# A change to a kernel

A Trainium2 kernel in raw Bass. Each change is traced through the code before it is run; then its result is given, and at the end why.

## The inputs

From the reference program:

~~~python
kernel_name = 'mk_xattn_ffn_d2_seqx_r8_b5cb1b'
~~~

The reference program's inputs, by name, type and shape:

~~~text
x: float32 [4, 512, 128]
ctx_1024: float32 [4, 77, 128]
mask_Bx1xSxS2_ik1: int32 [4, 1, 512, 77]
L0_xattn_W_q: float32 [128, 128]
L0_xattn_b_q: float32 [128]
L0_xattn_W_k: float32 [128, 128]
L0_xattn_b_k: float32 [128]
L0_xattn_W_v: float32 [128, 128]
L0_xattn_b_v: float32 [128]
L0_xattn_W_o: float32 [128, 128]
L0_xattn_b_o: float32 [128]
L0_ffn_ln1_g: float32 [128]
L0_ffn_ln1_b: float32 [128]
L0_ffn_ln2_g: float32 [128]
L0_ffn_ln2_b: float32 [128]
L0_ffn_wq: float32 [128, 128]
L0_ffn_bq: float32 [128]
L0_ffn_wk: float32 [128, 128]
L0_ffn_bk: float32 [128]
L0_ffn_wv: float32 [128, 128]
L0_ffn_bv: float32 [128]
L0_ffn_wo: float32 [128, 128]
L0_ffn_bo: float32 [128]
L0_ffn_gate_w: float32 [128, 8]
L0_ffn_gate_b: float32 [8]
L0_ffn_w1: float32 [8, 128, 512]
L0_ffn_b1: float32 [8, 512]
L0_ffn_w2: float32 [8, 512, 128]
L0_ffn_b2: float32 [8, 128]
L1_xattn_Wq: float32 [128, 128]
L1_xattn_bq: float32 [128]
L1_xattn_Wkv: float32 [128, 256]
L1_xattn_bkv: float32 [256]
L1_xattn_Wo: float32 [128, 128]
L1_xattn_bo: float32 [128]
L1_ffn_w_router: float32 [128]
L1_ffn_W1: float32 [128, 512]
L1_ffn_b1: float32 [512]
L1_ffn_W2: float32 [512, 128]
L1_ffn_b2: float32 [128]
~~~

## The kernel

This version passes the check below. Parts that the changes do not touch are left out, as marked.

~~~python
from contextlib import ExitStack
import concourse.bass as bass
from concourse import mybir
F32 = mybir.dt.float32
BF16 = mybir.dt.bfloat16
I32 = mybir.dt.int32
ALU = mybir.AluOpType
ACT = mybir.ActivationFunctionType
AX = mybir.AxisListType
B, S, D, SC = 4, 512, 128, 77
H = 16
DK = D // H
P = 128
NT = S // P
G, HG = 4, 4
NE, F = 8, 512
NF = F // P
TOPK = S // 2
EPS = 1e-5
PROD = 9 * DK
ALIBI = 6
CORNER = S - (S - SC) - 1
BIG = 2.0 ** 60
QSCALE = DK ** -0.5
MAXROW = P - 3
SCP = 96
W_NAMES = ["q0", "k0", "v0", "o0", "q1", "k1", "v1", "o1", "q2", "k2", "v2", "o2"]
C_NAMES = ["bq0", "bk0", "bq1", "bk1", "bq2", "bk2", "g1", "c1", "g2", "c2"]
R_NAMES = ["bv0", "bo0", "bv1", "bo1", "bv2", "bo2", "fb2", "router"]
RING = 3
NPROBS = [8, 4]
LEAD = 8
KINDS = {
    "load": (None, [("sp", 2.0)], []),
    "ctx": ("act_took", [("pe", 0.2), ("act", 0.3)], ["load"]),
    "mask": ("act_took", [("dve", 0.4), ("pe", 0.4), ("act", 0.5)], ["load"]),
    "z": ("act_took", [("pe", 0.9), ("act", 0.5)], ["norm"]),
    "q": ("act_took", [("pe", 1.0), ("act", 0.5)], ["z"]),
    "k": ("act_took", [("pe", 1.0), ("act", 0.5)], ["z"]),
    "rows": ("act_took", [("pe", 0.5), ("act", 0.5), ("dma", 2.5)], ["parts"]),
    "o": ("act_took", [("pe", 0.9), ("act", 0.5)], ["heads"]),
    "hot": ("act_took", [("pe", 0.5), ("act", 0.5)], ["logit"]),
    "ctxkv": ("dve_took", [("pe", 0.4), ("dve", 0.4)], ["ctx"]),
    "v": ("dve_took", [("pe", 0.9), ("dve", 0.9)], ["z"]),
    "heads": ("dve_took", [("pe", 0.9), ("dve", 0.5)], ["strips"]),
    "attn": ("dve_took", [("pe", 0.9), ("dve", 0.6)], ["o"]),
    "logit": ("dve_took", [("pe", 0.4), ("dve", 1.0)], ["z"]),
    "bias": ("dve_took", [("pe", 0.4), ("dve", 0.6)], ["hot"]),
    "rank": ("dve_took", [("pe", 0.9), ("dve", 6.0)], ["score"]),
    "max": ("max_taken", [("pe", 0.25), ("dve", 0.6)], ["split", "ctxsplit"]),
    "exp": ("probs", [("pe", 0.25), ("act", 0.48)], ["rows"]),
    "up": ("mid", [("pe", 0.9), ("act", 0.6)], ["z"]),
    "fup": ("mid", [("pe", 0.9), ("act", 0.6)], ["z"]),
    "split": (None, [("dve", 2.2), ("dma", 8.0)], ["q", "k"]),
    "ctxsplit": (None, [("dve", 0.8), ("dma", 8.0)], ["ctxkv"]),
    "parts": (None, [("dve", 0.6)], ["max"]),
    "pv": (None, [("pe", 0.8)], ["exp"]),
    "strips": (None, [("act", 0.5)], ["pv"]),
    "stats": (None, [("dve", 1.9), ("pool", 1.0)], ["attn", "acc", "load", "norm"]),
    "norm": (None, [("dve", 0.9)], ["stats"]),
    "residual": (None, [("pool", 1.0)], []),
    "base": (None, [("dve", 0.6)], []),
    "down": (None, [("pe", 0.9)], ["up", "fup"]),
    "acc": (None, [("dve", 1.0)], ["down"]),
    "score": (None, [("dve", 2.0), ("act", 1.5)], ["norm"]),
    "sum": (None, [("dve", 1.2)], ["down", "score"]),
    "out": (None, [("dve", 1.1)], ["sum"]),
}
USES_RING = {k for k, kind in KINDS.items() if kind[0]}
class Step:
    def __init__(self, st, kind, a=0, x=0):
        self.st, self.kind, self.a, self.x = st, kind, a, x
        self.n, self.bank, self.freed = 0, None, None
def attention_steps(st, a):
    steps, groups = [], G
    per = HG * NT if a == 1 else NT
    exps = HG * NT if a == 1 else HG
    emitted = 0
    def add(kind, x=0):
        steps.append(Step(st, kind, a, x))
    def take(n):
        nonlocal emitted
        for _ in range(n):
            if emitted < groups * per:
                add("max", emitted)
            emitted += 1
            if a == 1:
                if emitted % per == 0 and emitted <= groups * per:
                    add("parts", emitted // per - 1)
                if emitted % per == 3 and per < emitted < (groups + 1) * per:
                    add("rows", emitted // per - 1)
    if a == 1:
        take(per + LEAD)
    else:
        take(groups * per)
        add("parts")
        add("rows")
    total = groups * exps
    for e in range(total + 12):
        if e < total:
            add("exp", e)
            if a == 1:
                take(1)
        if e >= 5 and (e - 5) % HG == 0 and (e - 5) // HG < total // HG:
            k = (e - 5) // HG
            add("pv", k)
            if (k + 1) % (exps // HG) == 0:
                add("strips", (k + 1) // (exps // HG) - 1)
        if e >= exps + 4 and (e - exps - 4) % exps == 3 and (e - exps - 4) // exps < groups:
            add("heads", (e - exps - 4) // exps)
    have = {s.x for s in steps if s.kind == "heads"}
    for g in range(groups):
        if g not in have:
            add("heads", g)
    add("o")
    add("attn")
    return steps
def stream_steps(st):
    steps = []
    def add(kind, a=0, x=0):
        steps.append(Step(st, kind, a, x))
    if st == 0:
        add("load")
        add("ctx")
        add("mask")
        add("ctxkv")
        add("stats", 0)
        add("ctxsplit")
        add("norm", 0)
        add("residual", 0)
        add("z", 0)
        add("q", 0)
        add("split", 0, 0)
        steps += attention_steps(0, 0)
        add("stats", 1)
        add("norm", 1)
        add("stats", 2)
        add("residual", 1)
        add("norm", 2)
        add("z", 1)
        add("q", 1)
        add("k", 1)
        add("v", 1)
        add("split", 1, 0)
        add("split", 1, 1)
        steps += attention_steps(0, 1)
    else:
        add("load")
        add("stats", 0)
        add("base")
        add("norm", 0)
        add("z", 0)
        add("ctx")
        add("logit")
        add("up", 0, (0, 0))
        add("up", 0, (0, 1))
        add("hot")
        add("ctxkv")
        add("bias")
        add("ctxsplit")
        tiles = [(e, f) for e in range(NE) for f in range(NF)]
        for n, (e, f) in enumerate(tiles):
            if n + 2 < len(tiles):
                add("up", 0, tiles[n + 2])
            add("down", 0, (e, f))
            if f == NF - 1:
                add("acc", 0, e)
        add("stats", 1)
        add("residual", 2)
        add("norm", 1)
        add("z", 2)
        add("q", 2)
        add("split", 2, 0)
        steps += attention_steps(1, 2)
        add("stats", 2)
        add("norm", 2)
        add("z", 3)
        add("score")
        add("fup", 0, 0)
        add("fup", 0, 1)
        add("rank")
        for f in range(NF):
            if f + 2 < NF:
                add("fup", 0, f + 2)
            add("down", 1, (0, f))
        add("sum")
        add("out")
    seen = {}
    for s in steps:
        key = KINDS[s.kind][0] or s.kind
        s.n = seen.get(key, 0)
        seen[key] = s.n + 1
    ring = [s for s in steps if s.kind in USES_RING]
    for u, s in enumerate(ring):
        s.bank = u % RING
        if u >= RING:
            before = ring[u - RING]
            s.freed = (KINDS[before.kind][0], before.n + 1)
        else:
            before = [b for v, b in enumerate(ring) if v % RING == s.bank][-1]
            s.freed = (KINDS[before.kind][0], 0)
    return steps, seen
STEPS, TOTAL = zip(*[stream_steps(st) for st in range(2)])
def merged():
    free = {}
    done = [{}, {}]
    bank_free = [{}, {}]
    at, order = [0, 0], []
    starts = {}
    def start(q):
        ready = [done[q.st].get(k, 0.0) for k in KINDS[q.kind][2]]
        if q.kind == "exp" and q.a == 1:
            ready = [starts.get(("rows", q.x // (HG * NT)), 0.0)]
        if q.bank is not None:
            ready.append(bank_free[q.st].get(q.bank, 0.0))
        engine = KINDS[q.kind][1][0][0]
        return max([free.get(engine, 0.0)] + ready)
    while any(at[st] < len(STEPS[st]) for st in range(2)):
        ways = [(start(STEPS[st][at[st]]), at[st] / len(STEPS[st]), st) for st in range(2) if at[st] < len(STEPS[st])]
        when, _, st = min(ways)
        q = STEPS[st][at[st]]
        at[st] += 1
        order.append(q)
        for engine, us in KINDS[q.kind][1]:
            when = when if engine == "dma" else max(when, free.get(engine, 0.0))
            when += us
            if engine != "dma":
                free[engine] = when
        done[st][q.kind] = when
        if q.kind == "rows" and q.a == 1:
            starts["rows", q.x] = when
        if q.bank is not None:
            bank_free[st][q.bank] = when
    return order
def find(st, kind, a=None, x=None):
    return next(s for s in STEPS[st] if s.kind == kind and a in (None, s.a) and x in (None, s.x))
def build(nc, t):
    ctx = ExitStack()
    def sb(name, shape, dt=F32):
        return ctx.enter_context(nc.sbuf_tensor(name, shape, dt))
    def bank(name):
        return ctx.enter_context(nc.psum_tensor(name, [P, 512], F32))
    def sem(name):
        return ctx.enter_context(nc.semaphore(name))
    with ctx:
        w_sb = sb("w_sb", [P, len(W_NAMES), D])
        W = {n: w_sb[:, k, :] for k, n in enumerate(W_NAMES)}
        c_sb = sb("c_sb", [P, len(C_NAMES)])
        C = {n: c_sb[:, k:k + 1] for k, n in enumerate(C_NAMES)}
        qbias = sb("qbias", [P, 3])
        r_sb = sb("r_sb", [P, len(R_NAMES), D])
        R = {n: r_sb[:, k, :] for k, n in enumerate(R_NAMES)}
        gate_w = sb("gate_w", [P, NE])
        gate_b = sb("gate_b", [P, NE])
        w1 = sb("w1", [P, NE, F])
        b1 = sb("b1", [P, NE, NF])
        w2 = sb("w2", [P, NE, NF, D])
        b2 = sb("b2", [NE, D])
        fw1 = sb("fw1", [P, F])
        fb1 = sb("fb1", [P, NF])
        fw2 = sb("fw2", [P, NF, D])
        ident = sb("ident", [P, P])
        identb = sb("identb", [P, P], BF16)
        eye4 = sb("eye4", [SC, HG, SC], BF16)
        lower = sb("lower", [P, P])
        falling = sb("falling", [P, NE])
        halfneg = sb("halfneg", [P, NT])
        slopes = sb("slopes", [SC, 3, H, SC], BF16)
        corner = sb("corner", [SC, P], BF16)
        x0 = sb("x0", [P, NT, D])
        x1 = sb("x1", [P, NT, D])
        u1 = sb("u1", [P, NT, D])
        y = sb("y", [P, NT, D])
        x2 = sb("x2", [P, NT, D])
        x3 = sb("x3", [P, NT, D])
        mask_in = sb("mask_in", [P, NT, SC], I32)
        mask_neg = sb("mask_neg", [P, NT, SC], BF16)
        maskT = sb("maskT", [SCP, S], BF16)
        logit = sb("logit", [P, NT, NE])
        top = sb("top", [P, NT])
        hot = sb("hot", [P, NT, NE])
        pick = sb("pick", [P, NT, NE])
        hotT = sb("hotT", [NE, S])
        score = sb("score", [P, NT])
        junk = sb("junk", [P, S])
        counts = sb("counts", [P, NT, 3])
        rank = sb("rank", [P, NT])
        esig = sb("esig", [P, NT])
        weight = sb("weight", [P, NT])
        kp = sb("kp", [P, 3, S], BF16)
        qst01 = sb("qst01", [P, H, S], BF16)
        qst = [qst01, qst01, sb("qst2", [P, H, S], BF16)]
        kst = [sb("kst0", [P, H, SCP], BF16), sb("kst1", [P, H, S], BF16), sb("kst2", [P, H, SCP], BF16)]
        vx = [sb("vx0", [SCP, 1, H, 32]), sb("vx1", [P, NT, H, 32]), sb("vx2", [SCP, 1, H, 32])]
        class Stream:
            def __init__(self, st):
                def own(name, shape, dt=F32):
                    return sb(f"{name}_{st}", shape, dt)
                self.z = own("z", [P, NT, D])
                self.zT = own("zT", [P, S])
                self.res = own("res", [P, NT, D])
                self.stats = own("stats", [P, NT, 6])
                self.meanvar = own("meanvar", [P, NT, 2])
                self.vareps = own("vareps", [P, NT])
                self.rstd = own("rstd", [P, NT])
                self.lin = own("lin", [P, S])
                self.rest = own("rest", [P, S])
                self.qp = own("qp", [P, 3, S], BF16)
                self.ctx_in = own("ctx_in", [SC, D])
                self.ctxT = own("ctxT", [P, SC])
                self.kc = own("kc", [P, SC])
                self.kcr = own("kcr", [P, SC])
                self.kcp = own("kcp", [P, 3, SC], BF16)
                self.negmax = own("negmax", [P, NT, H])
                self.negrest = own("negrest", [P, NT, H])
                self.negp = own("negp", [P, NT, 3, H], BF16)
                self.mT = own("mT", [3 * H, S], BF16)
                self.probs = own("probs", [P, NPROBS[st], S])
                self.strips = self.lin
                self.rden = own("rden", [P, NT, HG])
                self.ring = [bank(f"ring{st}_{k}") for k in range(RING)]
                self.acc = bank(f"acc{st}")
        streams = [Stream(0), Stream(1)]
        mid = streams[1].probs
        counted = {
            "sync": "x_loaded ctx_loaded mask_loaded kctx_filled q_filled k_filled rows_filled stored",
            "tensor": "for_act for_dve max_scores scores for_mid pv_done down_done",
            "scalar": "act_took probs mid strips_ready sig_ready",
            "vector": "dve_took max_taken mask_num var_ready z_ready split_done kctx_parts kctx_lin max_parts "
                      "base_ready acc_done score_ready weight_ready summed out_ready",
            "gpsimd": "rstd_ready res_ready",
        }
        batch_counts = [{
            "x_loaded": 16 * (1 - st), "ctx_loaded": 16, "mask_loaded": 16 * (1 - st), "kctx_filled": 16 * 9,
            "stored": 16 * st, "q_filled": 16 * 9 * (2 - st), "k_filled": 16 * 9 * (1 - st),
            "rows_filled": 16 * sum(q.kind == "rows" for q in STEPS[st]),
            "for_act": TOTAL[st]["act_took"], "for_dve": TOTAL[st]["dve_took"], "max_scores": TOTAL[st]["max_taken"],
            "scores": TOTAL[st]["probs"], "for_mid": TOTAL[st].get("mid", 0), "pv_done": TOTAL[st]["pv"],
            "down_done": TOTAL[st].get("down", 0), "strips_ready": G * (2 - st), "sig_ready": st,
            "mask_num": 1 - st, "var_ready": 3, "z_ready": 3, "split_done": TOTAL[st]["split"], "kctx_parts": 1,
            "kctx_lin": 1, "max_parts": TOTAL[st]["parts"], "base_ready": st, "acc_done": NE * st,
            "score_ready": st, "weight_ready": st, "summed": st, "out_ready": st,
            "rstd_ready": 3, "res_ready": TOTAL[st]["residual"],
            "act_took": TOTAL[st]["act_took"], "dve_took": TOTAL[st]["dve_took"], "max_taken": TOTAL[st]["max_taken"],
            "probs": TOTAL[st]["probs"], "mid": TOTAL[st].get("mid", 0),
        } for st in range(2)]
        signals = [{n: sem(f"{n}_{st}") for names in counted.values() for n in names.split()} for st in range(2)]
        sig0, sig1 = signals
        per_batch = {signals[st][n]: count for st in range(2) for n, count in batch_counts[st].items()}
        consts, consts2, ones, ones1, cleared, cleared1, padded, pool_chain, qbias_ready, dma_order = (
            sem(n) for n in ("consts", "consts2", "ones", "ones1", "cleared", "cleared1", "padded", "pool_chain",
                             "qbias_ready", "dma_order"))
        chains = [sem(f"dve_chain{k}") for k in range(3)]
        def start_at_one(eng, name):
            for st in range(2):
                for n in counted[name].split():
                    eng.sem_inc(signals[st][n], 1)
        def counter(eng):
            def at(semaphore, b, count):
                per = per_batch[semaphore]
                if isinstance(b, int):
                    return per * b + (1 + count)
                value = eng.alloc_register()
                eng.reg_add(value, eng.to_reg(per * b), 1 + count)
                return value
            return at
        def run(eng, body):
            for q in STEPS[0]:
                body(0, q, 0)
            with eng.Fori(0, B - 1) as j:
                for q in merged():
                    body(j + 1 if q.st == 0 else j, q, 1)
            for q in STEPS[1]:
                body(B - 1, q, 2)
        N_CONST, N_CONST2 = 7, 16
        block = ctx.enter_context(nc.Block())
        @block.sync
        def _(sp):
            start_at_one(sp, "sync")
            def constants():
                for dst, name in [(ident, "ident"), (halfneg, "halfneg"), (c_sb, "c"), (w_sb, "w"),
                                  (identb, "identb"), (eye4, "eye4")]:
                    sp.dma_start(dst[:], t[name]).then_inc(consts, 16)
                sp.dma_start(r_sb[:], t["r"].partition_broadcast(P)).then_inc(consts, 16)
                sp.wait_ge(cleared, 3)
                sp.dma_start(kst[0][MAXROW:P, :, 0:SC], t["kones"][:, :, 0:SC]).then_inc(ones, 16)
            def constants_of_later_steps():
                sp.wait_ge(cleared1, 3)
                sp.dma_start(kst[1][MAXROW:P], t["kones"]).then_inc(ones1, 16)
                sp.dma_start(kst[2][PROD:PROD + ALIBI, :, 0:SC], t["kalibi"]).then_inc(consts2, 16)
                sp.dma_start(kst[2][MAXROW:P, :, 0:SC], t["kones"][:, :, 0:SC]).then_inc(consts2, 16)
                sp.dma_start(qst[2][PROD:PROD + ALIBI], t["qalibi"]).then_inc(consts2, 16)
                sp.dma_start(gate_b[:], t["gate_b"].partition_broadcast(P)).then_inc(consts2, 16)
                for dst, name in [(slopes, "slopes"), (corner, "corner"), (fb1, "fb1"), (b1, "b1"), (b2, "b2"),
                                  (gate_w, "gate_w"), (lower, "lower"), (falling, "falling"), (w1, "w1"), (w2, "w2"),
                                  (fw1, "fw1"), (fw2, "fw2")]:
                    sp.dma_start(dst[:], t[name]).then_inc(consts2, 16)
            def spread(dst, parts, width, filled, is_query):
                for i3 in range(3):
                    for j3 in range(3):
                        row = (i3 * 3 + j3) * DK
                        to = dst[row:row + DK, :, 0:width]
                        sp.dma_start(to.rearrange("d h t -> d (h t)") if width == S else to,
                                     parts[:, i3 if is_query else j3, :]).then_inc(filled, 16)
            at = counter(sp)
            def body(b, q, section):
                st, v, sig = q.st, streams[q.st], signals[q.st]
                if q.kind == "load":
                    took = at(sig["for_act"], b, 0)
                    if st == 0:
                        masked, added = at(sig["mask_num"], b, 0), at(sig["res_ready"], b, 0)
                        sp.wait_ge(sig["mask_num"], masked)
                        sp.wait_ge(sig["res_ready"], added)
                    sp.wait_ge(sig["for_act"], took)
                    sp.sem_inc(dma_order, 1)
                    if st == 0:
                        sp.dma_start(x0[:], t["x"][bass.ds(b, 1)].rearrange("o (t p) d -> p (o t) d", p=P))\
                            .then_inc(sig0["x_loaded"], 16)
                    sp.dma_start(v.ctx_in[:], t["ctx"][bass.ds(b, 1)].rearrange("o k d -> (o k) d"))\
                        .then_inc(sig["ctx_loaded"], 16)
                    if st == 0:
                        sp.dma_start(mask_in[:], t["mask"][bass.ds(b, 1)].rearrange("o e (t p) k -> p (o e t) k", p=P))\
                            .then_inc(sig0["mask_loaded"], 16)
                    if section == 0:
                        constants()
                elif q.kind == "ctxsplit":
                    sp.wait_ge(sig["kctx_parts"], at(sig["kctx_parts"], b, 1))
                    spread(kst[2 * st], v.kcp, SC, sig["kctx_filled"], False)
                elif q.kind == "split":
# ... lines 430 to 432 left out
                    else:
                        spread(kst[1], kp, S, sig["k_filled"], False)
                elif q.kind == "rows":
                    nh, h0 = (HG, q.x * HG) if q.a == 1 else (H, 0)
                    sp.wait_ge(sig["act_took"], at(sig["act_took"], b, q.n + 1))
                    sp.dma_start(qst[q.a][MAXROW:P, h0:h0 + nh].rearrange("p h t -> p (h t)"),
                                 v.mT[0:3 * nh, :]).then_inc(sig["rows_filled"], 16)
                    if section == 0 and q.a == 0:
                        constants_of_later_steps()
                elif q.kind == "out":
# ... lines 443 to 449 left out
        def _(pool):
# ... lines 451 to 458 left out
            def body(b, q, section):
# ... lines 460 to 464 left out
                elif q.kind == "residual":
# ... lines 466 to 475 left out
                    nc.gpsimd.tensor_tensor(v.res[:], x[:], R[f"bo{q.a}"].unsqueeze(1).to_broadcast([P, NT, D]),
                                            ALU.add)\
                        .then_inc(sig["res_ready"], 1)
                    if section == 0 and q.a == 0:
                        pool.wait_ge(sig0["res_ready"], 1 + 1)
                        for k, clear in enumerate((kst[1][P // 2:P], kst[2][:], qst[2][P // 2:P])):
                            if k:
                                pool.wait_ge(cleared1, k)
# ... lines 484 to 487 left out
        def _(act):
# ... lines 489 to 493 left out
            def body(b, q, _):
                st, v, sig = q.st, streams[q.st], signals[q.st]
                if KINDS[q.kind][0] == "act_took":
                    src = v.ring[q.bank]
                    src_b = src[:, 0:256].bitcast(BF16)
# ... lines 499 to 501 left out
                    elif q.kind == "mask":
                        ins = nc.scalar.activation(maskT[0:SC], src_b[0:SC, :], ACT.Copy)
                    elif q.kind == "z" and (st, q.a) in ((0, 1), (1, 0)):
                        g, c = ("g1", "c1") if st == 0 else ("g2", "c2")
                        ins = nc.scalar.activation(v.zT[:], src[:], ACT.Identity, bias=C[c], scale=C[g])
                    elif q.kind in ("z", "o"):
                        ins = nc.scalar.activation(v.zT[:], src[:], ACT.Copy)
                    elif q.kind in ("q", "k"):
# ... lines 510 to 513 left out
                        else:
                            ins = nc.scalar.activation(v.lin[:], src[:], ACT.Identity, bias=C["bk1"])
                    elif q.kind == "rows":
                        nh = HG if q.a == 1 else H
                        rows = find(st, "parts", q.a, q.x).n
                        act.wait_ge(sig["rows_filled"], at(sig["rows_filled"], b, 16 * rows))
                        ins = nc.scalar.activation(v.mT[0:3 * nh, :], src_b[0:3 * nh, :], ACT.Copy)
                    elif q.kind == "hot":
                        ins = nc.scalar.activation(hotT[:], src[0:NE, :], ACT.Copy)
                    ins.then_inc(sig["act_took"], 1)
                elif q.kind == "exp":
                    rows = P if q.a == 1 else SCP
                    act.wait_ge(sig["scores"], at(sig["scores"], b, q.n + 1))
                    act.wait_ge(sig["pv_done"], at(sig["pv_done"], b, max(q.n - NPROBS[st] + HG, 0) // HG))
                    nc.scalar.activation(v.probs[0:rows, q.n % NPROBS[st]], v.ring[q.bank][0:rows, :], ACT.Exp)\
                        .then_inc(sig["probs"], 1)
                elif q.kind == "strips":
                    groups = G * (q.a if st == 0 else 0) + q.x
                    last = find(st, "pv", q.a, (q.x + 1) * (NT if q.a == 1 else 1) - 1)
                    act.wait_ge(sig["pv_done"], at(sig["pv_done"], b, last.n + 1))
                    before = [s for s in STEPS[st] if s.kind == "heads"]
                    act.wait_ge(sig["for_dve"], at(sig["for_dve"], b, before[groups - 1].n + 1 if groups else 0))
                    nc.scalar.activation(v.strips[:], v.acc[:], ACT.Copy).then_inc(sig["strips_ready"], 1)
                elif q.kind == "up":
                    act.wait_ge(sig["for_mid"], at(sig["for_mid"], b, q.n + 1))
                    act.wait_ge(sig1["down_done"], at(sig1["down_done"], b, max(q.n - NF + 1, 0)))
                    e, f = q.x
                    nc.scalar.activation(mid[:, f], v.ring[q.bank][:], ACT.Relu, bias=b1[:, e, f:f + 1])\
                        .then_inc(sig["mid"], 1)
                elif q.kind == "fup":
                    act.wait_ge(sig["for_mid"], at(sig["for_mid"], b, q.n + 1))
                    nc.scalar.activation(mid[:, q.x], v.ring[q.bank][:], ACT.Gelu_apprx_tanh, bias=fb1[:, q.x:q.x + 1])\
# ... lines 546 to 551 left out
        def _(pe):
# ... lines 553 to 557 left out
            def transposes(dst, src, eye):
                for k in range(NT):
                    ins = nc.tensor.transpose(dst[:, k * P:(k + 1) * P], src(k), eye)
                return ins
            at = counter(pe)
            def body(b, q, section):
                st, v, sig = q.st, streams[q.st], signals[q.st]
                if st == 1 and not waited[0]:
                    waited[0] = True
                    pe.wait_ge(consts2, 16 * N_CONST2)
# ... lines 568 to 580 left out
                elif q.kind == "mask":
                    pe.wait_ge(sig0["mask_num"], at(sig0["mask_num"], b, 1))
                    transposes(dst_b[0:SC], lambda k: mask_neg[:, k, :], identb[:]).then_inc(sig["for_act"], 1)
                elif q.kind == "z":
                    norm = [[0, 2], [0, None, 1, 2]][st][a]
                    pe.wait_ge(sig["z_ready"], at(sig["z_ready"], b, norm + 1))
                    transposes(dst, lambda k: v.z[:, k, :], ident[:]).then_inc(sig["for_act"], 1)
                elif q.kind in ("q", "k"):
                    pe.wait_ge(sig["act_took"], at(sig["act_took"], b, find(st, "z", a).n + 1))
                    nc.tensor.matmul(dst[:], W[f"{q.kind}{a}"], v.zT[:], start=True, stop=True)\
                        .then_inc(sig["for_act"], 1)
                elif q.kind == "v":
# ... lines 593 to 595 left out
                    ins.then_inc(sig["for_dve"], 1)
                elif q.kind == "max":
                    if section == 0 and x == 0:
                        pe.wait_ge([ones, ones1][a], 16)
                    if x == 0:
# ... lines 601 to 607 left out
                    else:
# ... lines 609 to 621 left out
                        for c in range(HG):
                            h = g * HG + c
                            ins = nc.tensor.matmul(dst[:, c * SC:(c + 1) * SC], qst[a][0:MAXROW, h, k * P:(k + 1) * P],
                                                   kst[a][0:MAXROW, h, 0:SC], start=first and c == 0, stop=True,
                                                   skip_group_check=True)
                    ins.then_inc(sig["max_scores"], 1)
                elif q.kind == "rows":
                    nh = HG if a == 1 else H
                    pe.wait_ge(sig["max_parts"], at(sig["max_parts"], b, find(st, "parts", a, x).n + 1))
                    for k in range(NT):
                        cols = v.negp[:, k].rearrange("p a h -> p (a h)")
                        for r0 in range(0, 3 * nh, 32):
                            r1 = min(3 * nh, r0 + 32)
                            ins = nc.tensor.transpose(dst_b[r0:r1, k * P:(k + 1) * P], cols[:, r0:r1], identb[:])
                    ins.then_inc(sig["for_act"], 1)
                elif q.kind == "exp":
                    if a == 1:
                        g, k, c = x // (HG * NT), x % (HG * NT) // HG, x % HG
# ... lines 640 to 657 left out
                    ins.then_inc(sig["scores"], 1)
                elif q.kind == "pv":
                    pe.wait_ge(sig["probs"], at(sig["probs"], b, HG * (q.n + 1)))
                    g, k = divmod(x, NT) if a == 1 else (x, 0)
# ... lines 662 to 669 left out
                    for c in range(HG):
                        ins = nc.tensor.matmul(v.acc[32 * c:32 * c + 32, :], vx[a][:, k, g * HG + c, :],
                                               v.probs[0:m, (HG * q.n + c) % NPROBS[st], :], start=k == 0,
                                               stop=(k == NT - 1 or a != 1))
                    ins.then_inc(sig["pv_done"], 1)
                elif q.kind == "heads":
                    pe.wait_ge(sig["strips_ready"], at(sig["strips_ready"], b, G * (a if st == 0 else 0) + x + 1))
                    transposes(dst, lambda k: v.strips[:, k * P:(k + 1) * P], ident[:])\
                        .then_inc(sig["for_dve"], 1)
                elif q.kind == "o":
                    pe.wait_ge(sig["dve_took"], at(sig["dve_took"], b, find(st, "heads", a, G - 1).n + 1))
                    transposes(dst, lambda k: v.z[:, k, :], ident[:]).then_inc(sig["for_act"], 1)
                elif q.kind == "attn":
                    pe.wait_ge(sig["act_took"], at(sig["act_took"], b, find(st, "o", a).n + 1))
# ... lines 684 to 693 left out
                elif q.kind == "hot":
                    pe.wait_ge(sig1["dve_took"], at(sig1["dve_took"], b, find(1, "logit").n + 1))
                    transposes(dst[0:NE], lambda k: hot[:, k, :], ident[:]).then_inc(sig1["for_act"], 1)
                elif q.kind == "bias":
                    pe.wait_ge(sig1["act_took"], at(sig1["act_took"], b, find(1, "hot").n + 1))
# ... lines 699 to 701 left out
                    ins.then_inc(sig1["for_dve"], 1)
                elif q.kind in ("up", "fup"):
                    if q.kind == "up":
                        e, f = x
                        weights = w1[:, e, f * P:(f + 1) * P]
# ... lines 707 to 710 left out
                    nc.tensor.matmul(dst[:], weights, v.zT[:], start=True, stop=True).then_inc(sig1["for_mid"], 1)
                elif q.kind == "down":
                    e, f = x
                    pe.wait_ge(sig1["mid"], at(sig1["mid"], b, q.n + 1))
                    if f == 0:
                        if a == 0 and e == 0:
                            pe.wait_ge(sig1["summed"], at(sig1["summed"], b, 0))
                        elif a == 0:
# ... lines 719 to 722 left out
                    for k in range(NT):
                        ins = nc.tensor.matmul(v.acc[:, k * P:(k + 1) * P], mid[:, f, k * P:(k + 1) * P], weights,
                                               start=(f == 0 and k == 0), stop=(f == NF - 1), skip_group_check=True)
                    ins.then_inc(sig1["down_done"], 1)
                elif q.kind == "rank":
                    pe.wait_ge(sig1["score_ready"], at(sig1["score_ready"], b, 1))
                    transposes(dst, lambda k: score[:, k:k + 1].to_broadcast([P, P]), ident[:])\
                        .then_inc(sig1["for_dve"], 1)
            run(pe, body)
        @block.vector
        def _(dve):
# ... lines 734 to 745 left out
            LINKS = 91
            at = counter(dve)
            def body(b, q, section):
                st, v, sig = q.st, streams[q.st], signals[q.st]
                if st == 1 and not waited[0]:
                    waited[0] = True
                    dve.wait_ge(consts2, 16 * N_CONST2)
                def link(ins):
                    links[section] += 1
                    ins.then_inc(chains[section], 1)
                    turn = (b - 1 if st == 0 else b) if section == 1 else 0
                    dve.wait_ge(chains[section], LINKS * turn + links[section])
                def split(parts, src, rest):
                    link(nc.vector.tensor_copy(parts(0), src))
                    link(nc.vector.tensor_tensor(rest, src, parts(0), ALU.subtract))
                    link(nc.vector.tensor_copy(parts(1), rest))
                    return nc.vector.tensor_tensor(parts(2), rest, parts(1), ALU.subtract)
                a, x = q.a, q.x
                src = v.ring[q.bank] if q.bank is not None else None
                if KINDS[q.kind][0] == "dve_took":
                    dve.wait_ge(sig["for_dve"], at(sig["for_dve"], b, q.n + 1))
                if q.kind == "mask":
# ... lines 768 to 779 left out
                elif q.kind == "ctxsplit":
                    dve.wait_ge(sig["kctx_lin"], at(sig["kctx_lin"], b, 1))
                    dve.wait_ge(sig["kctx_filled"], at(sig["kctx_filled"], b, 0))
                    split(lambda p3: v.kcp[:, p3], v.kc[:], v.kcr[:]).then_inc(sig["kctx_parts"], 1)
                elif q.kind == "stats":
                    xin = [[x0, x1, u1], [y, x2, x3]][st][a]
# ... lines 786 to 813 left out
                elif q.kind == "split":
# ... lines 815 to 820 left out
                    parts = v.qp if x == 0 else kp
                    split(lambda p3: parts[:, p3, :], v.lin[:], v.rest[:]).then_inc(sig["split_done"], 1)
                elif q.kind == "v":
                    for k in range(NT):
# ... lines 825 to 827 left out
                    ins.then_inc(sig["dve_took"], 1)
                elif q.kind == "max":
                    dve.wait_ge(sig["max_scores"], at(sig["max_scores"], b, q.n + 1))
                    if a == 1:
                        h, k = divmod(x, NT)
                        if x % (HG * NT) == 0:
                            dve.wait_ge(sig["max_parts"], at(sig["max_parts"], b, find(st, "parts", 1, h // HG).n))
                        nc.vector.tensor_reduce(v.negmax[:, k, h % HG:h % HG + 1], src[:], AX.X, ALU.max,
                                                negate=True).then_inc(sig["max_taken"], 1)
                    else:
# ... lines 838 to 840 left out
                        nc.vector.tensor_reduce(v.negmax[:, k, g * HG:(g + 1) * HG],
                                                src[:, 0:HG * SC].rearrange("p (h k) -> p h k", k=SC),
                                                AX.X, ALU.max, negate=True).then_inc(sig["max_taken"], 1)
                elif q.kind == "parts":
                    nh = HG if a == 1 else H
                    last = find(st, "max", a, (HG * NT * (x + 1) if a == 1 else G * NT) - 1)
                    dve.wait_ge(sig["max_taken"], at(sig["max_taken"], b, last.n + 1))
                    before = [s for s in STEPS[st] if s.kind == "rows"]
                    dve.wait_ge(sig["for_act"], at(sig["for_act"], b, before[q.n - 1].n + 1 if q.n else 0))
                    parts = v.negp[:].rearrange("p k a h -> p k (a h)")[:, :, 0:3 * nh]\
                        .rearrange("p k (a h) -> p k a h", a=3)
                    split(lambda p3: parts[:, :, p3, :], v.negmax[:, :, 0:nh], v.negrest[:, :, 0:nh])\
                        .then_inc(sig["max_parts"], 1)
                elif q.kind == "heads":
                    dve.wait_ge(sig["dve_took"], at(sig["dve_took"], b, q.n))
                    view = src[:].rearrange("p (t c j) -> p t c j", t=NT, j=32)
# ... lines 857 to 861 left out
                elif q.kind == "attn":
                    dve.wait_ge(sig["res_ready"], at(sig["res_ready"], b, find(st, "residual", a).n + 1))
                    dst = [x1, y, x3][a]
                    if st == 0 and section:
                        dve.wait_ge(sig1["base_ready"], at(sig1["base_ready"], b - 1, 1))
                        dve.wait_ge(sig1["z_ready"], at(sig1["z_ready"], b - 1, 1))
# ... lines 868 to 874 left out
                elif q.kind == "logit":
                    link(nc.vector.tensor_tensor(logit[:], src[:, 0:NT * NE].rearrange("p (t e) -> p t e", e=NE),
                                                 gate_b[:].unsqueeze(1).to_broadcast([P, NT, NE]), ALU.add))
                    link(nc.vector.tensor_reduce(top[:], logit[:], AX.X, ALU.max))
                    link(nc.vector.tensor_tensor(pick[:], logit[:], top[:].unsqueeze(2).to_broadcast([P, NT, NE]),
                                                 ALU.is_equal))
                    link(nc.vector.tensor_tensor(pick[:], pick[:],
                                                 falling[:].unsqueeze(1).to_broadcast([P, NT, NE]), ALU.mult))
                    link(nc.vector.tensor_reduce(top[:], pick[:], AX.X, ALU.max))
                    nc.vector.tensor_tensor(hot[:], falling[:].unsqueeze(1).to_broadcast([P, NT, NE]),
                                            top[:].unsqueeze(2).to_broadcast([P, NT, NE]), ALU.is_equal)\
                        .then_inc(sig1["dve_took"], 1)
                elif q.kind == "bias":
                    dve.wait_ge(sig1["base_ready"], at(sig1["base_ready"], b, 1))
                    nc.vector.tensor_tensor(x2[:], x2[:], src[:].rearrange("p (t d) -> p t d", d=D), ALU.add)\
                        .then_inc(sig1["dve_took"], 1)
                elif q.kind == "acc":
                    dve.wait_ge(sig1["down_done"], at(sig1["down_done"], b, NF * (x + 1)))
                    if x:
# ... lines 894 to 896 left out
                    for k in range(NT):
                        ins = nc.vector.scalar_tensor_tensor(
                            out=x2[:, k, :], in0=v.acc[:, k * P:(k + 1) * P], scalar=hot[:, k, x:x + 1],
                            in1=x2[:, k, :], op0=ALU.mult, op1=ALU.add)
                    ins.then_inc(sig1["acc_done"], 1)
# ... lines 902 to 923 left out
                elif q.kind == "sum":
# ... lines 925 to 933 left out
                    nc.vector.tensor_tensor(junk[:].rearrange("p (t d) -> p t d", d=D),
                                            v.acc[:].rearrange("p (t d) -> p t d", d=D),
                                            R["fb2"].unsqueeze(1).to_broadcast([P, NT, D]), ALU.add)\
                        .then_inc(sig1["summed"], 1)
# ... lines 938 to 947 left out
def shape_constants():
    import numpy as np
    bf = np.dtype("bfloat16")
    def parts(a):
        out, rest = [], a.astype(np.float32)
        for _ in range(3):
            p = rest.astype(bf)
            out.append(p)
            rest = rest - p.astype(np.float32)
        return out
    slope = np.array([2.0 ** (-8.0 * (h + 1) / H) for h in range(H)], np.float32)
    eye = np.eye(SC, dtype=np.float32)
# ... lines 960 to 964 left out
    return {
# ... lines 966 to 972 left out
        "falling": np.tile(np.arange(NE, 0, -1).astype(np.float32), (P, 1)),
# ... lines 974 to 978 left out
def kernel(**inputs):
# ... lines 980 to 1007 left out
    tensors = {k: nc.dram_tensor(f"in_{k}", v.shape, mybir.dt.from_np(v.dtype), kind="ExternalInput").ap()
               for k, v in arrays.items()}
    tensors["out"] = nc.dram_tensor("out_dram", (B, S, D), F32, kind="ExternalOutput").ap()
    build(nc, tensors)
    result = run_bass_kernel_spmd(nc, [{f"in_{k}": v for k, v in arrays.items()}], core_ids=[0])
    return result.results[0]["out_dram"]
~~~

## The check

Each version is built for the chip and then run in the instruction-level simulator with its race detector on. The run must end, and the outputs must be finite and agree with the reference within bounds. A version can fail by a data race, a semaphore race, a deadlock, NaN or inf, wrong values, a read of memory that it has not written, or a refusal by the build. The simulator fills memory that was never written with NaN and refuses most reads of bytes that still belong to an earlier tile.

## Change 1, to the kernel above

~~~diff
--- before.py
+++ after.py
@@ -66,6 +66,8 @@
     "sum": (None, [("dve", 1.2)], ["down", "score"]),
     "out": (None, [("dve", 1.1)], ["sum"]),
 }
+HOP = 0.1
+BIAS = [8.0, 8.0]
 USES_RING = {k for k, kind in KINDS.items() if kind[0]}
 class Step:
     def __init__(self, st, kind, a=0, x=0):
@@ -205,30 +207,33 @@
     free = {}
     done = [{}, {}]
     bank_free = [{}, {}]
-    at, order = [0, 0], []
-    starts = {}
+    taken, order = [0, 0], []
     def start(q):
-        ready = [done[q.st].get(k, 0.0) for k in KINDS[q.kind][2]]
-        if q.kind == "exp" and q.a == 1:
-            ready = [starts.get(("rows", q.x // (HG * NT)), 0.0)]
+        seen = done[q.st]
+        ready = [seen[k][-1] for k in KINDS[q.kind][2] if k in seen]
+        if q.kind == "exp":
+            ready = [seen["rows"][-1 if q.a != 1 else (0 if q.st else 1) + q.x // (HG * NT)]]
+        elif q.kind == "pv":
+            ready = [seen["exp"][HG * (q.n + 1) - 1]]
+        elif q.kind == "down":
+            ready = [(seen["up"] + seen.get("fup", []))[q.n]]
+            if q.x[1] == 0 and q.x[0]:
+                ready.append(seen["acc"][q.x[0] - 1])
         if q.bank is not None:
             ready.append(bank_free[q.st].get(q.bank, 0.0))
-        engine = KINDS[q.kind][1][0][0]
-        return max([free.get(engine, 0.0)] + ready)
-    while any(at[st] < len(STEPS[st]) for st in range(2)):
-        ways = [(start(STEPS[st][at[st]]), at[st] / len(STEPS[st]), st) for st in range(2) if at[st] < len(STEPS[st])]
-        when, _, st = min(ways)
-        q = STEPS[st][at[st]]
-        at[st] += 1
+        return max([free.get(KINDS[q.kind][1][0][0], 0.0)] + [r + HOP for r in ready])
+    while any(taken[st] < len(STEPS[st]) for st in range(2)):
+        ways = [(start(q), BIAS[st] * taken[st] / len(STEPS[st]), st, q) for st in range(2)
+                for q in STEPS[st][taken[st]:taken[st] + 1]]
+        when, _, st, q = min(ways, key=lambda way: (way[0] + way[1], way[2]))
+        taken[st] += 1
         order.append(q)
-        for engine, us in KINDS[q.kind][1]:
-            when = when if engine == "dma" else max(when, free.get(engine, 0.0))
+        for k, (engine, us) in enumerate(KINDS[q.kind][1]):
+            when = when if engine == "dma" else max(when + HOP * (k > 0), free.get(engine, 0.0))
             when += us
             if engine != "dma":
                 free[engine] = when
-        done[st][q.kind] = when
-        if q.kind == "rows" and q.a == 1:
-            starts["rows", q.x] = when
+        done[st].setdefault(q.kind, []).append(when)
         if q.bank is not None:
             bank_free[st][q.bank] = when
     return order
~~~

### Trace

1. The diff, hunk by hunk.
 - Hunk 1 adds the host constants `HOP = 0.1` and `BIAS = [8.0, 8.0]`.
 - Hunk 2 rewrites `merged()`. `done[st][kind]` becomes a list of finish times, `starts` goes, and `start` looks up indexed entries for `exp`, `pv` and `down`. The choice key becomes start time plus 8 × progress, and `HOP` is added between engines.
 - No buffer, bank, semaphore, shape or instruction is edited. Only the interleaving of stream 0 (batch j+1) with stream 1 (batch j) inside `eng.Fori(0, B - 1)` can move.

2. Do the names resolve? `starts` and the old local `at` were used only in `merged()`. The `at` of the engine bodies is `counter(...)`, a different name binding. `min(ways, key=lambda way: (way[0] + way[1], way[2]))` compares numbers only, so the `Step` objects in the tuples are never compared. The inner `for q in STEPS[st][taken[st]:taken[st] + 1]` yields one step, or none when a stream is finished; the while condition guarantees at least one.

3. Can `seen["rows"][...]` fail at build for `exp`?
 - Stream 0, a=0: `take(16)`, `parts` and `rows` precede exp 0, so `[-1]` exists. Stream 1, a=2 has the same form.
 - Stream 0, a=1 uses index 1 + x // 16, entry 0 being the a=0 rows. `take(24)` puts rows 0 at emitted 19, before exp 0.
 - After exp e the emitted count is 25 + e. Rows 1 comes at emitted 35 (e = 10), before exp 16. Rows 2 comes at 51 (e = 26), before exp 32. Rows 3 comes at 67 (e = 42), before exp 48. The last exp, 63, uses index 4 of five entries. No lookup fails.

4. `pv` reads `seen["exp"][HG * (q.n + 1) - 1]`. Within one attention, pv k is added after exp 4k+5, and index 4k+3 is needed. In stream 0 the a=1 pvs begin at n = 4, after 16 earlier exps. pv n=4 needs index 19 and 22 entries exist. The last, n = 19, needs index 79 of 80. Stream 1 starts at n = 0 with 16 exps and ends at index 15. All are in range.

5. `down` reads `(seen["up"] + seen.get("fup", []))[q.n]`.
 - First trip: n = 0, with three ups present. Middle: n = 16 is (4, 0), and up 18 was just added; `seen["acc"][3]` was appended after down (3, 3).
 - n = 31 has 32 ups. The second phase has n = 32 to 35, against 32 ups plus `fup` entries. At n = 32 three fups exist, and at n = 35 all four do.
 - There `q.x` is (0, f), so the acc branch is skipped. The list building closes with no exception.

6. Is the order identical on all engines? `merged()` reads only module constants and fresh local lists, so each engine's `run` gets the same sequence. Every step of each stream appears once, because `taken[st]` advances by one.
 Counters such as `q.n`, `q.bank` and `q.freed` come from `stream_steps`, computed before the merge. Batch totals in `per_batch` are therefore untouched.

7. Could the DVE chain count go wrong? `link` adds one to `links[section]`, increments `chains[section]` and waits for `LINKS * turn + links[section]` on the same queue. The values follow emission order. For stream 0 `turn` is b - 1 = j and for stream 1 it is b = j, so both agree in one loop trip. The total of 91 is a sum over the same steps in any order. Only DVE increments in the printed code, and it waits after each, so a reordered chain still meets exact values.

8. Could the new order deadlock? Waits within a stream point to earlier steps of that stream, whose order is preserved. For example, up n waits for `down_done` of max(n-3, 0), and down n-2 comes after it, so the requirement ends at down n-4. Reordering against the other stream cannot invert that. What remains is a wait across streams.
 The printed one is in DVE `attn`: `if st == 0 and section:` waits for `base_ready` and `z_ready` of stream 1, batch b - 1. It covers a=0 as well as a=1. If stream 1's `base` or `norm 0` came after stream 0's first `attn` in the merged order, DVE would wait for its own later instruction.

9. The merge, by hand. Stream 0 has 11 steps before attention, then 16 max, parts, rows, 16 exp, 4 pv, 4 strips, 4 heads, o and attn, so the first `attn` is index 58. Stream 1 needs indices 1 to 3.
 - Stream 0 `load` starts at 0 and frees sp at 2.0. Stream 0 `ctx` is then ready at 2.1, plus 8/232. Stream 1 `load` starts at 2.0 with key 2.0, so it is taken and ends at 4.0.
 - Stream 1 `stats` can start near 4.1. `base` has no dependencies, and `norm` follows `stats` (1.9 DVE, 0.1 hop, 1.0 pool) at roughly 7 to 10 with DVE contention.
 - Stream 0 meanwhile needs ctx, mask, ctxkv, stats, norm, z and q, then `split` costs 2.2 plus 8.0 dma before `max` can start. Its `attn` lies tens of microseconds later.
 - The bias can shift a choice by at most 8. For stream 1's early steps it is a small fraction, while stream 0 at index 58 carries 2.0, which favours stream 1. `base` and `norm 0` come first by a wide margin, so the wait is satisfiable.

10. Is `y` still safe? Stream 0 writes it in attn a=1, much later still. Stream 1 reads it in stats, norm and base; `z_ready` and `base_ready` gate the overwrite explicitly, not by merge position.
 Stream 1's read of the previous trip's `y` crosses the loop iteration, which the merge cannot change. The base and norm bodies are left out, so their same-engine waits cannot be confirmed in print.

11. Other memory shared between streams. Rings, `acc`, `lin`, `probs`, `negp`, `mT` and `zT` are per `Stream`; `mid` is stream 1's own `probs`. `qst01`, `kst0`, `kst1`, `kp`, `x0` and `u1` belong to stream 0. `qst2`, `kst2`, `x2`, `x3` and the printed uses of `junk` and `hot` belong to stream 1. With separate `ring{st}_{k}` and `acc{st}` banks, the new adjacency puts no two engines in one bank; the Trainium skill's rule on PSUM collisions concerns one bank and quadrant.

12. Constants. `waited[0]` places the `consts2` wait at the first stream 1 step on PE and DVE. Stream 0 already ran a full batch in section 0 without that wait, so stream 0 steps moved ahead of it in the loop need nothing new. Every stream 1 step still follows it.

13. SP carries all loads and spreads in merged order. The Trainium skill says that DMA completion is not FIFO per issuing engine, so issue order alone does not show that an earlier DMA has landed. The printed loads and spreads use per-stream semaphores (`ctx_loaded`, `kctx_filled`, `rows_filled`). Their values per stream are unchanged, and the two streams do not share these counters. The full `split` and `out` bodies are left out.

14. Weighing. No lookup fails, counts are independent of the order, and the sole printed cross-stream wait stays behind its producers. The riskiest access is the overwrite of `y` by stream 0's `attn` while stream 1 may still read it, closed by `dve.wait_ge(sig1["base_ready"], ...)` with the `z_ready` wait beside it. The residual risk is an unseen order-dependent line. The forecast is a pass.

Verdict before the run: it passes the check (chance of passing: 90 in 100).

### Result

The version deadlocked.

~~~text
DeadlockException: Deadlock detected!
simulate(): machine quiescent with 7 timeline(s) still parked — deadlock:
  Core 0: PE waits for ACT, ACT waits for PE.
  The program has branches, so an instruction said to be still to come may never run.
  Core 0: PE is stuck at I-4559 (RegisterAlu, just before kernel.py:640): probs_0 (Sem116) is 137 and must be >= 138. ACT I-893 (Activation, kernel.py:533) adds 1 on each pass of its loop, and ACT is stuck in that loop at I-1662; 79 more instructions would add to it.
  Core 0: ACT is stuck at I-1662 (Activation, kernel.py:541): for_dve_1 (Sem146) is 5 and must be >= 6. PE I-2864 (Matmult, kernel.py:696) adds 1 on each pass of its loop, and PE is stuck in that loop at I-4559; 17 more instructions would add to it.
  Core 0: SP is stuck at I-296 (DMACopy, kernel.py:443): act_took_0 (Sem115) is 27 and must be >= 28. ACT I-772 (Activation, kernel.py:506) adds 1 on each pass of its loop, and ACT is stuck in that loop at I-1662; 13 more instructions would add to it.
  Core 0: PL is stuck at I-433 (TensorTensor, kernel.py:468): var_ready_1 (Sem160) is 3 and must be >= 4. DVE I-5911 (TensorScalarPtr, kernel.py:809) adds 1 on each pass of its loop, and DVE is stuck in that loop at I-6884; 5 more instructions would add to it.
  Core 0: DVE is stuck at I-6884 (RegisterAlu, just before kernel.py:862): for_dve_1 (Sem146) is 5 and must be >= 6. PE I-2864 (Matmult, kernel.py:696) adds 1 on each pass of its loop, and PE is stuck in that loop at I-4559; 17 more instructions would add to it.
~~~

## Trying a fix

No step found this; step 8 misses it. Stream 1's `strips` 2 on ACT reuses the single strip buffer and waits for `for_dve_1` >= 1 + 5, PE's `heads` 1. `attention_steps` places strips 2 at e = 13 but heads 1 at e = 15. PE stands before that, at stream 0's `rows` 3, whose bank needs exp 40 (n = 56): `probs_0` >= 1 + 80 + 57 = 138. ACT has that exp behind strips 2. The new keys in `merged()` put these stream 0 steps into the gap. The same slip: stream 1's exp 4 waits for pv 0, placed at e = 5, because only 4 probs slots exist. Each of these two producers should precede its waiter. Mending the step lists covers every merge; moving the keys would not, and both waits guard real reuse.

~~~diff
--- before.py
+++ after.py
@@ -99,4 +99,6 @@
         add("rows")
     total = groups * exps
+    pv_at = min(5, NPROBS[st] - 1)
+    heads_at = exps + 7 if a == 1 else 6
     for e in range(total + 12):
         if e < total:
@@ -104,11 +106,11 @@
             if a == 1:
                 take(1)
-        if e >= 5 and (e - 5) % HG == 0 and (e - 5) // HG < total // HG:
-            k = (e - 5) // HG
+        if e >= pv_at and (e - pv_at) % HG == 0 and (e - pv_at) // HG < total // HG:
+            k = (e - pv_at) // HG
             add("pv", k)
             if (k + 1) % (exps // HG) == 0:
                 add("strips", (k + 1) // (exps // HG) - 1)
-        if e >= exps + 4 and (e - exps - 4) % exps == 3 and (e - exps - 4) // exps < groups:
-            add("heads", (e - exps - 4) // exps)
+        if e >= heads_at and (e - heads_at) % exps == 0 and (e - heads_at) // exps < groups:
+            add("heads", (e - heads_at) // exps)
     have = {s.x for s in steps if s.kind == "heads"}
     for g in range(groups):
~~~

Stream 1 now has pv k and strips k at e = 3 + 4k and heads k at 6 + 4k, before strips k + 1 at 7 + 4k; pv k precedes exp 4k + 4. Stream 0's a = 0 heads also precede the next strips, and a = 1 is unchanged. Totals and `LINKS` stay, while banks and `freed` are recomputed. The risk is a left-out wait that still looks ahead, or one that relied on the old spacing. Chance of passing: 87 in 100.

The patched version passed the check.

The run confirms that the patched step lists end without deadlock, race or wrong value in the simulator; the patched version was not run on a chip. It does not prove the `pv` hunk, because no run tested it apart from the `heads` hunk. The patch cures the fault and keeps the new merge keys. The words "covers every merge" hold for these two waits only: stream 0's `attn` still needs stream 1's `base` and `norm` 0 ahead of it in the merge. The patch gives up stream 1's two-exp lead before each `pv` but the last, which had none. More slots in `NPROBS[1]`, if they fit, would be another way to put `pv` ahead of the `exp` that waits for it.

## Why change 1 failed

The deciding rule is in-order issue with blocking waits. The Trainium skill's pages on TensorE and PSUM give ACT a strict FIFO and keep MATMULs in program order, so a chip would hang too. A wait that looks ahead in its own stream's list therefore holds back every step of the other stream queued behind it. Before the change, the merge order alone protected these lines.

The trace in hindsight. Step 8 went wrong: "Waits within a stream point to earlier steps of that stream, whose order is preserved." Its one worked example was `up` against `down`. Neither the `strips` wait on `heads` nor the `exp` wait on `pv_done` was set against `attention_steps`.

Step 8 further treated "a wait across streams" as the only remaining coupling. Both streams share the in-order PE and ACT queues, so a forward wait inside one stream depends on what the other places in the gap. Step 14 leans on the same gap: "the sole printed cross-stream wait stays behind its producers" holds, but it does not rule out a deadlock. The lookup counts in steps 3 to 5 and the index counts in step 9 recount correctly, and the `y` reasoning in step 10 stands.

To carry over. When a change reorders the merge of two step lists on shared in-order engines, compare every wait with its producer's place in its own list, slot-reuse waits included. A wait whose producer comes later is safe only if nothing that must run before that producer, in either stream and through any engine, needs work queued behind the wait.
